# A change to a kernel

A Trainium2 kernel in raw Bass. Each change is traced through the code before it is run; then its result is given, and at the end why.

## The inputs

The reference program's inputs, by name, type and shape:

~~~text
x: float32 [12500, 256]
src: int32 [200000]
dst: int32 [200000]
L0_gnn_eps: float32 [1]
L0_gnn_W1: float32 [256, 512]
L0_gnn_b1: float32 [512]
L0_gnn_W2: float32 [512, 256]
L0_gnn_b2: float32 [256]
L0_gnn_gamma: float32 [256]
L0_gnn_beta: float32 [256]
L0_ffn_gate_w: float32 [256, 8]
L0_ffn_gate_b: float32 [8]
L0_ffn_w1: float32 [8, 256, 1024]
L0_ffn_b1: float32 [8, 1024]
L0_ffn_w2: float32 [8, 1024, 256]
L0_ffn_b2: float32 [8, 256]
~~~

## The kernel

This version passes the check below. Parts that the changes do not touch are left out, as marked.

~~~python
from contextlib import ExitStack
import numpy as np
import concourse.bass as bass
from concourse import mybir
ALU = mybir.AluOpType
ACT = mybir.ActivationFunctionType
AX = mybir.AxisListType
RMAX = bass.bass_isa.ReduceOp.max
F32 = mybir.dt.float32
F16 = mybir.dt.float16
I32 = mybir.dt.int32
U32 = mybir.dt.uint32
U8 = mybir.dt.uint8
P = 128
N = 12500
D = 256
NE = 200000
NX = 8
F = 1024
CAP = -(-5 * N // (4 * NX))
DK = D // P
# ... lines 22 to 24 left out
QT = 4
QN = QT * P
NQ = -(-N // QN)
NB = NQ * QT
ET = -(-NE // P)
EFULL = NE // P
ETAIL = NE - EFULL * P
GT = 8
RG = 4
NG = -(-ET // (GT * RG)) * RG
EP = NG * GT
PAD_DST = NB * P - QN + 255
SLOTS = QN * -(-CAP // QN)
# ... lines 38 to 44 stand in the diff
SKIP = float(1 << 24)
assert NQ % R5 == 0 and NG % RG == 0 and D == 2 * P and PAD_DST >= N
def walk(engine, stages, count, ring):
    def step(s):
        for stage, lag in stages:
            if 0 <= s - lag < count:
                stage(s - lag, (s - lag) % ring, (s - lag) // ring)
    for s in range(ring):
        step(s)
    with engine.Fori(1, count // ring - 1) as it:
        for j in range(ring):
            for stage, lag in stages:
                stage(it * ring + j - lag, (j - lag) % ring, it if j >= lag else it - 1)
    for s in range(count - ring, count + max(lag for _, lag in stages)):
        step(s)
def wait_count(engine, sem, value, register, step=1):
    if isinstance(value, int):
        engine.wait_ge(sem, value)
    else:
        engine.wait_ge(sem, register)
        engine.reg_add(register, register, step)
def counter(engine, name, start):
    register = engine.alloc_register(name)
    engine.reg_mov(register, start)
    return register
def at(q, n=1):
    return bass.ds(q * n, n)
def kernel_program(nc, x, src, dst, src_tail, dst_tail, eps, W1, b1, W2, b2, gamma, beta, gate_w, gate_b,
                   w1, xb1, w2, xb2, out):
    table = nc.dram_tensor("table", (NB * P, 2 * D), F16, kind="Internal").ap()
    buf = nc.dram_tensor("slot_rows", (NX * SLOTS, ROW), F32, kind="Internal").ap()
    with ExitStack() as whole:
        def keep(name, shape, dt):
            return whole.enter_context(nc.sbuf_tensor(name, shape, dt))
# ... lines 79 to 81 left out
        with ExitStack() as gnn:
            def hold(name, shape, dt):
                return gnn.enter_context(nc.sbuf_tensor(name, shape, dt))
            nodes = hold("nodes", [P, NQ, QT * D], F32)
            src_all = hold("src_all", [P, EP], I32)
            dst_all = hold("dst_all", [P, EP], F32)
            ctl = hold("ctl", [P, NG], I32)
            base = hold("base", [P, NB], F32)
            iota = hold("iota", [P, P], F16)
            stats = hold("stats", [P, DK, NQ * 6], F32)
# ... lines 92 to 97 left out
            stage_norm(nc, x, src, dst, src_tail, dst_tail, eps, W1, b1, W2, b2, gamma, beta, table,
                       ident, onesf, epsc, nodes, src_all, dst_all, ctl, base, iota, W1s, W2s, b1s, b2s, gam, bet)
            stage_edges(nc, table, buf, ident, nodes, src_all, dst_all, ctl, base, iota, stats, W1s, W2s, b1s, b2s)
            stage_route(nc, x, gate_w, gate_b, buf, out, ident, onesf, epsc, nodes, stats, gam, bet)
        stage_experts(nc, buf, w1, xb1, w2, xb2, out, ident)
def stage_norm(nc, x, src, dst, src_tail, dst_tail, eps, W1, b1, W2, b2, gamma, beta, table,
               ident, onesf, epsc, nodes, src_all, dst_all, ctl, base, iota, W1s, W2s, b1s, b2s, gam, bet):
    with ExitStack() as ctx:
        def sb(name, shape, dt):
            return ctx.enter_context(nc.sbuf_tensor(name, shape, dt))
        def sem(name):
            return ctx.enter_context(nc.semaphore(name))
        xin = sb("n_xin", [P, R5, QT, D], F32)
        pair = sb("n_pair", [P, R5, QT, 2 * D], F16)
        st = sb("n_st", [P, R5, QT, 6], F32)
        mv = sb("n_mv", [P, R5, QT, 2], F32)
        sd = sb("n_sd", [P, R5, QT], F32)
        off = sb("n_off", [P, R5, QT], F32)
        epsl = sb("n_epsl", [P, 1], F32)
        rsl = sb("n_rsl", [P, R5, QT], F32)
        selfs = sb("n_selfs", [P, 1], F32)
        epsb = sb("n_epsb", [P, 1], F32)
# ... lines 120 to 129 left out
        s_x = [sem(f"n_x{j}") for j in range(R5)]
        s_tab = [sem(f"n_tab{j}") for j in range(R5)]
        s_pad, s_src, s_dst, s_w, s_eps = sem("n_pad"), sem("n_src"), sem("n_dst"), sem("n_w"), sem("n_eps_in")
        s_self, s_epsc, s_const, s_id = sem("n_self"), sem("n_epsc"), sem("n_const"), sem("n_id")
        s_stat, s_var, s_std, s_rst, s_xn = sem("n_stat"), sem("n_var"), sem("n_std"), sem("n_rst"), sem("n_xn")
        s_hi, s_term, s_lo = sem("n_hi"), sem("n_term"), sem("n_lo")
        s_ext, s_all, s_rng = sem("n_ext_s"), sem("n_all"), sem("n_rng")
        with nc.Block() as block:
            @block.sync
            def _(sp):
                def load(q, j, rnd):
                    if not (isinstance(rnd, int) and rnd == 0):
                        sp.wait_ge(s_lo, q - R5 + 1)
                        sp.wait_ge(s_term, q - R5 + 1)
                    if isinstance(q, int) and q == NQ - 1:
                        sp.dma_start(xin[:, j, 0, :], x[q * QN:q * QN + P, :]).then_inc(s_x[j], 16)
                        sp.dma_start(xin[0:N - q * QN - P, j, 1, :], x[q * QN + P:N, :]).then_inc(s_x[j], 16)
                    else:
                        sp.dma_start(xin[:, j, :, :],
                                     x[at(q, QN), :].rearrange("(t p) d -> p t d", p=P)).then_inc(s_x[j], 16)
                def store(q, j, rnd):
                    sp.wait_ge(s_lo, q + 1)
                    sp.dma_start(table[at(q, QN), :].rearrange("(t p) d -> p t d", p=P),
                                 pair[:, j, :, :]).then_inc(s_tab[j], 16)
                sp.dma_start(epsb[:, :], eps.unsqueeze(0).broadcast_to((P, 1))).then_inc(s_eps, 16)
# ... lines 155 to 163 left out
                with sp.Fori(1, NQ // R5 - 1) as it:
                    for j in range(R5):
                        store(it * R5 + j - R5, j, it - 1)
                        load(it * R5 + j, j, it)
                for q in range(NQ - R5, NQ):
                    store(q - R5, q % R5, q // R5 - 1)
                    load(q, q % R5, q // R5)
                for q in range(NQ - R5, NQ):
                    store(q, q % R5, q // R5)
                for j in range(R5):
                    sp.wait_ge(s_tab[j], 16 * (NQ // R5))
                sp.wait_ge(s_src, 32)
            @block.gpsimd
# ... lines 177 to 183 stand in the diff
                nc.gpsimd.iota(base[:, :], pattern=[[P, NB]], base=0, channel_multiplier=0,
                               allow_small_or_imprecise_dtypes=True).then_inc(s_const, 1)
                nc.gpsimd.iota(iota[:, :], pattern=[[1, P]], base=0, channel_multiplier=0,
                               allow_small_or_imprecise_dtypes=True).then_inc(s_const, 1)
                pool.wait_ge(s_id, 1)
                nc.gpsimd.affine_select(out=ident[:, :], in_=ident[:, :], compare_op=ALU.not_equal, fill=1.0,
                                        base=0, pattern=[[-1, P]], channel_multiplier=1).then_inc(s_id, 1)
                def term(q, j, rnd):
                    wait_count(pool, s_xn, q + 1, normed)
                    nc.gpsimd.tensor_tensor(nodes[:, at(q), :].rearrange("p a b -> p (a b)"),
                                            xin[:, j, :, :].rearrange("p t d -> p (t d)"),
                                            selfs[:, 0:1].broadcast_to((P, QT * D)), ALU.mult).then_inc(s_term, 1)
                def extremes(q, j, rnd):
# ... lines 197 to 199 left out
                                                       ext[:, :, :].rearrange("p a g -> p (a g)"), P,
                                                       RMAX).then_inc(s_all, 1)
                normed = counter(pool, "n_normed", R5 + 1)
                pool.wait_ge(s_self, 1)
                walk(pool, [(term, 0), (extremes, 0)], NQ, R5)
                pool.wait_ge(s_id, 2)
                pool.wait_ge(s_const, 4)
            @block.scalar
            def _(act):
                act.dma_start(W1s[:, :, :], W1.rearrange("(k p) f -> p k f", p=P)).then_inc(s_w, 16)
                act.dma_start(W2s[:, :, :], W2.rearrange("(k p) f -> p k f", p=P)).then_inc(s_w, 16)
                with nc.allow_non_contiguous_dma(reason="small vectors"):
                    for tile, vector in ((b1s, b1), (b2s, b2), (gam, gamma), (bet, beta)):
# ... lines 213 to 219 stand in the diff
                    for t in range(QT):
                        ins = nc.scalar.activation(xin[:, j, t, :], xin[:, j, t, :], ACT.Identity,
                                                   bias=off[:, j, t:t + 1], scale=rsl[:, j, t:t + 1])
                    ins.then_inc(s_xn, 1)
# ... lines 224 to 238 stand in the diff
                    if isinstance(q, int) and q == NQ - 1:
                        dve.wait_ge(s_x[j], 16 * rnd + 32)
                    else:
                        dve.wait_ge(s_x[j], rnd * 16 + 16)
                    for t in range(QT):
                        ins = nc.vector.bn_stats(st[:, j, t, :], xin[:, j, t, :])
                    ins.then_inc(s_stat, 1)
                    wait_count(dve, s_stat, q + 1, stat_seen)
                    for t in range(QT):
                        ins = nc.vector.bn_aggr(mv[:, j, t, :], st[:, j, t, :])
                    ins.then_inc(s_var, 1)
                def norm(q, j, rnd):
                    dve.wait_ge(s_std, q + 1)
                    nc.vector.reciprocal(rsl[:, j, :], sd[:, j, :]).then_inc(s_rst, 1)
                    dve.wait_ge(s_rst, q * 2 + 1)
                    nc.vector.scalar_tensor_tensor(out=off[:, j, :], in0=mv[:, j, :, 0], scalar=-1.0,
# ... lines 255 to 263 stand in the diff
                    if q == 3:
                        dve.wait_ge(s_dst, 32)
                        nc.vector.tensor_copy(dst_all[:, :], dsti[:, :]).then_inc(s_rng, 1)
                        dve.wait_ge(s_rng, 1)
                        by_group = dst_all[:, :].rearrange("p (g t) -> p g t", t=GT)
                        nc.vector.tensor_reduce(low_of[:, :], by_group, AX.X, ALU.min).then_inc(s_ext, 1)
                        nc.vector.tensor_reduce(ext[:, 1, :], by_group, AX.X, ALU.max).then_inc(s_ext, 1)
                        dve.wait_ge(s_ext, 2)
                        nc.vector.tensor_scalar(ext[:, 0, :], low_of[:, :], -1.0, None, ALU.mult).then_inc(s_ext, 1)
                    if q == NQ - R5:
                        link = [1]
                        def then(ins):
# ... lines 276 to 279 left out
                        nc.vector.tensor_scalar(blki[:, 0, :], allx[:, 0, :], -1.0, None, ALU.mult).then_inc(s_rng, 1)
# ... lines 281 to 291 left out
                        then(nc.vector.tensor_scalar(packed[:, 0, :], blks[:, 1, :], 128.0, 128.0, ALU.mult, ALU.add))
                        then(nc.vector.scalar_tensor_tensor(out=packed[:, 1, :], in0=sfs[:, :], scalar=16384.0,
                                                            in1=packed[:, 0, :], op0=ALU.mult, op1=ALU.add))
                        nc.vector.tensor_tensor(ctl[:, :], packed[:, 1, :], blks[:, 0, :], ALU.add)
                walk(dve, [(stat, 0), (norm, 1), (low, 2), (ranges, 0)], NQ, R5)
def stage_edges(nc, table, buf, ident, nodes, src_all, dst_all, ctl, base, iota, stats, W1s, W2s, b1s, b2s):
    with ExitStack() as ctx:
        def sb(name, shape, dt):
            return ctx.enter_context(nc.sbuf_tensor(name, shape, dt))
        def psum(name, shape, dt):
            return ctx.enter_context(nc.psum_tensor(name, shape, dt))
        def sem(name):
            return ctx.enter_context(nc.semaphore(name))
# ... lines 305 to 313 stand in the diff
        zero = sb("e_zero", [P, ZR * ROW], F32)
        sums = psum("e_sums", [P, 2, 2 * D], F32)
        turned = psum("e_turned", [P, DK, QN], F32)
        up = psum("e_up", [P, 2, QN], F32)
        down = psum("e_down", [P, DK, QN], F32)
# ... lines 319 to 328 stand in the diff
            def _(sp):
                sp.wait_ge(s_zero, 1)
                with sp.Fori(0, NX * SLOTS // (P * ZR)) as c:
                    sp.wait_ge(s_got[0], c * (16 * GT) + 16 * GT)
                    sp.dma_start(buf[at(c, P * ZR), :].rearrange("(p r) d -> p (r d)", p=P),
                                 zero[:, :]).then_inc(s_zeroed, 16)
                sp.wait_ge(s_zeroed, 16 * (NX * SLOTS // (P * ZR)))
            @block.gpsimd
            def _(pool):
                free = pool.alloc_register("free")
                have = pool.alloc_register("have")
                pool.reg_mov(free, 1)
                pool.reg_mov(have, 1)
                nc.gpsimd.memset(zero[:, :], 0.0).then_inc(s_zero, 1)
                with pool.Fori(0, NG // RG) as it:
                    for r in range(RG):
                        pool.wait_ge(s_free, free)
                        pool.reg_add(free, free, 1)
                        nc.gpsimd.tensor_copy(idx[:, r, :], src_all[:, at(it * RG + r, GT)]).then_inc(s_idx, 1)
                        pool.wait_ge(s_idx, have)
                        pool.reg_add(have, have, 1)
                        for t in range(GT):
                            pool.indirect_dma_start(
                                got[:, r, t, :], None, table,
                                bass.IndirectOffsetOnAxis(ap=idx[:, r, t:t + 1], axis=0)).then_inc(s_got[r], 16)
            @block.tensor
            def _(pe):
# ... lines 356 to 370 stand in the diff
                            pe.wait_ge(s_mid, q * H1C + c - 1)
                        for k in range(DK):
                            ins = nc.tensor.matmul(up[:, c % 2, :], W1s[:, k, c * P:(c + 1) * P], hT[:, k, :],
                                                   start=(k == 0), stop=(k == DK - 1))
                        ins.then_inc(s_up, 1)
                    pe.wait_ge(s_mid, q * H1C + H1C)
                    for c in range(DK):
                        for k in range(H1C):
# ... lines 379 to 384 stand in the diff
                        first = pe.snap(word % 128)
                        end = pe.snap((word // 128) % 128)
                        whole = pe.snap(word // 16384)
                        pe.wait_ge(s_got[r], it * (16 * GT) + 16 * GT)
                        with pe.Fori(first, end):
                            half = pe.snap(turn) % 2
                            pe.wait_ge(s_hot, turn)
# ... lines 392 to 410 stand in the diff
                        nc.scalar.activation(mid[:, c, :], up[:, c % 2, :], ACT.Relu,
                                             bias=b1s[:, c:c + 1]).then_inc(s_mid, 1)
                    act.wait_ge(s_down, q + 1)
                    for c in range(DK):
                        nc.scalar.activation(
                            nodes[:, at(q), c * QN:(c + 1) * QN].rearrange("p a b -> p (a b)"), down[:, c, :],
                            ACT.Identity, bias=b2s[:, c:c + 1]).then_inc(s_h2, 1)
                with act.Fori(0, NQ) as q:
                    mlp(q)
            @block.vector
            def _(dve):
                turn = dve.alloc_register("turn")
                done = dve.alloc_register("done")
                last = dve.alloc_register("last")
# ... lines 425 to 442 stand in the diff
                with dve.Fori(0, NG // RG) as it:
                    for r in range(RG):
                        word = dve.value_load(ctl[0:1, at(it * RG + r)], min_val=0, max_val=1 << 20)
                        first = dve.snap(word % 128)
                        end = dve.snap((word // 128) % 128)
                        whole = dve.snap(word // 16384)
# ... lines 449 to 462 stand in the diff
                            half = dve.snap((dve.snap(turn) + 1) % 2)
# ... lines 464 to 491 stand in the diff
            return ctx.enter_context(nc.sbuf_tensor(name, shape, dt))
        def psum(name, shape, dt):
            return ctx.enter_context(nc.psum_tensor(name, shape, dt))
        def sem(name):
            return ctx.enter_context(nc.semaphore(name))
        bnv = sb("r_bnv", [P, DK, 2], F32)
        bns = sb("r_bns", [P, DK], F32)
        bnr = sb("r_bnr", [P, DK], F32)
        scale = sb("r_scale", [P, DK], F32)
        ms = sb("r_ms", [P, DK], F32)
        shift = sb("r_shift", [P, DK], F32)
        gw = sb("r_gw", [P, DK, NX], F32)
# ... lines 504 to 507 left out
        xin = sb("r_xin", [P, R5, QT, D], F32)
        row = sb("r_row", [P, R5, QT, ROW], F32)
        hbn = sb("r_hbn", [P, DK, QN], F32)
        xn = sb("r_xn", [P, QT, D], F32)
        xT = sb("r_xT", [P, DK, QN], F32)
        st = sb("r_st", [P, R5, QT, 6], F32)
        mv = sb("r_mv", [P, R5, QT, 2], F32)
        sd = sb("r_sd", [P, R5, QT], F32)
# ... lines 516 to 519 left out
        hot = sb("r_hot", [P, QT, NX], F32)
# ... lines 521 to 529 left out
        back = psum("r_back", [P, DK, QN], F32)
        logit = psum("r_logit", [P, QT, NX], F32)
        count = psum("r_count", [P, QT, NX], F32)
        s_gw, s_const, s_tri, s_rows, s_bn = sem("r_gw_s"), sem("r_const"), sem("r_tri_s"), sem("r_rows"), sem("r_bn")
        s_bnsd = sem("r_bnsd")
        s_x = [sem(f"r_x{j}") for j in range(R5)]
        s_out = [sem(f"r_out{j}") for j in range(R5)]
        s_scat = [sem(f"r_scat{j}") for j in range(R5)]
        s_hbn, s_turn, s_x2, s_var, s_std, s_rstd, s_xn, s_back, s_xT, s_logit = (
            sem("r_hbn_s"), sem("r_turn"), sem("r_x2_s"), sem("r_var"), sem("r_std"), sem("r_rstd"), sem("r_xn_s"),
            sem("r_back_s"), sem("r_xT_s"), sem("r_logit_s"))
        s_stat, s_hotv, s_hot, s_count, s_slotv, s_slot, s_node = (
            sem("r_stat"), sem("r_hotv"), sem("r_hot_s"), sem("r_count_s"), sem("r_slotv"), sem("r_slot_s"),
            sem("r_node_s"))
        with nc.Block() as block:
            @block.sync
            def _(sp):
                sp.dma_start(gw[:, :, :], gate_w.rearrange("(k p) e -> p k e", p=P)).then_inc(s_gw, 16)
                sp.dma_start(gb[:, :], gate_b.unsqueeze(0).broadcast_to((P, NX))).then_inc(s_gw, 16)
                def load(q, j, rnd):
                    if not (isinstance(rnd, int) and rnd == 0):
                        sp.wait_ge(s_x2, q - R5 + 1)
                    if isinstance(q, int) and q == NQ - 1:
                        sp.dma_start(xin[:, j, 0, :], x[q * QN:q * QN + P, :]).then_inc(s_x[j], 16)
                        sp.dma_start(xin[0:N - q * QN - P, j, 1, :], x[q * QN + P:N, :]).then_inc(s_x[j], 16)
                    else:
                        sp.dma_start(xin[:, j, :, :],
                                     x[at(q, QN), :].rearrange("(t p) d -> p t d", p=P)).then_inc(s_x[j], 16)
                def store(q, j, rnd):
                    sp.wait_ge(s_x2, q + 1)
                    if isinstance(q, int) and q == NQ - 1:
                        sp.dma_start(out[q * QN:q * QN + P, :], row[:, j, 0, 0:D]).then_inc(s_out[j], 16)
                        sp.dma_start(out[q * QN + P:N, :], row[0:N - q * QN - P, j, 1, 0:D]).then_inc(s_out[j], 16)
                    else:
                        sp.dma_start(out[at(q, QN), :].rearrange("(t p) d -> p t d", p=P),
                                     row[:, j, :, 0:D]).then_inc(s_out[j], 16)
                walk(sp, [(load, 0), (store, 3)], NQ, R5)
                for j in range(R5):
                    sp.wait_ge(s_out[j], 16 * (NQ // R5) + (16 if j == (NQ - 1) % R5 else 0))
            @block.gpsimd
            def _(pool):
                ready = counter(pool, "r_ready", R5 + 1)
                nc.gpsimd.memset(row[:, :, :, D + 3:D + 4], 0.0).then_inc(s_rows, 1)
                nc.gpsimd.memset(seen[:, :, :], 0.0).then_inc(s_const, 1)
                nc.gpsimd.iota(rev[:, :], pattern=[[-1, NX]], base=NX, channel_multiplier=0,
                               allow_small_or_imprecise_dtypes=True).then_inc(s_const, 1)
                nc.gpsimd.iota(node1[:, :], pattern=[[P, NB]], base=1, channel_multiplier=1,
                               allow_small_or_imprecise_dtypes=True).then_inc(s_const, 1)
                nc.gpsimd.affine_select(out=tri[:, :], in_=onesf[:, :], compare_op=ALU.is_ge, fill=0.0,
                                        base=0, pattern=[[1, P]], channel_multiplier=-1).then_inc(s_tri, 1)
                bound = pool.to_reg(NX * SLOTS - 1)
                def scatter(q, j, rnd):
                    wait_count(pool, s_slot, q + 1, ready)
                    for t in range(QT):
                        pool.indirect_dma_start(
                            buf, bass.IndirectOffsetOnAxis(ap=slots[:, j, t:t + 1], axis=0), row[:, j, t, :], None,
# ... lines 586 to 588 left out
                for j in range(R5):
                    pool.wait_ge(s_scat[j], 16 * QT * (NQ // R5))
            @block.tensor
            def _(pe):
                def turn(q, j, rnd):
# ... lines 594 to 600 left out
                    ins.then_inc(s_turn, 1)
# ... lines 602 to 610 left out
                def gate(q, j, rnd):
                    pe.wait_ge(s_xT, q + 1)
                    if not (isinstance(q, int) and q == 0):
                        pe.wait_ge(s_hot, q)
# ... lines 615 to 619 left out
                def counts(q, j, rnd):
                    pe.wait_ge(s_hot, q + 1)
# ... lines 622 to 630 left out
            def _(act):
                act.wait_ge(s_bn, 1)
                nc.scalar.activation(bns[:, :], bnv[:, :, 1], ACT.Sqrt, bias=epsc[:, 0:1]).then_inc(s_bnsd, 1)
                act.wait_ge(s_bn, 2)
                def norm(q, j, rnd):
                    if not (isinstance(q, int) and q == 0):
                        act.wait_ge(s_turn, q)
# ... lines 638 to 650 left out
                def std(q, j, rnd):
                    act.wait_ge(s_var, q + 1)
                    nc.scalar.activation(sd[:, j, :], mv[:, j, :, 1], ACT.Sqrt, bias=epsc[:, 0:1]).then_inc(s_std, 1)
                def columns(q, j, rnd):
# ... lines 655 to 657 left out
                    nc.scalar.activation(xT[:, :, :], back[:, :, :], ACT.Identity).then_inc(s_xT, 1)
                walk(act, [(columns, 3), (rows, 2), (norm, 0), (std, 1)], NQ, R5)
            @block.vector
            def _(dve):
# ... lines 662 to 667 left out
                nc.vector.tensor_tensor(scale[:, :], bnr[:, :], gam[:, :], ALU.mult).then_inc(s_node, 1)
                dve.wait_ge(s_node, 2)
                nc.vector.tensor_tensor(ms[:, :], bnv[:, :, 0], scale[:, :], ALU.mult).then_inc(s_node, 1)
                dve.wait_ge(s_node, 3)
                nc.vector.tensor_tensor(shift[:, :], bet[:, :], ms[:, :], ALU.subtract).then_inc(s_bn, 1)
# ... lines 673 to 676 left out
                def add(q, j, rnd):
                    dve.wait_ge(s_turn, q + 1)
# ... lines 679 to 685 left out
                    nc.vector.tensor_tensor(row[:, j, :, 0:D], turned[:, :, :], xin[:, j, :, :],
                                            ALU.add).then_inc(s_x2, 1)
# ... lines 688 to 690 left out
                    ins.then_inc(s_stat, 1)
                    wait_count(dve, s_stat, q + 1, stat_seen)
# ... lines 693 to 695 left out
                def norm(q, j, rnd):
                    dve.wait_ge(s_std, q + 1)
                    nc.vector.reciprocal(row[:, j, :, D], sd[:, j, :]).then_inc(s_rstd, 1)
# ... lines 699 to 702 left out
                def pick(q, j, rnd):
# ... lines 704 to 719 left out
                    nc.vector.tensor_tensor(hot[:, :, :], rev[:, :].unsqueeze(1).broadcast_to((P, QT, NX)),
                                            best[:, :].unsqueeze(2).broadcast_to((P, QT, NX)),
                                            ALU.is_equal).then_inc(s_hotv, 1)
# ... lines 723 to 725 left out
                    nc.vector.tensor_tensor(seen[:, QT, :], seen[:, QT - 1, :], hot[:, QT - 1, :],
                                            ALU.add).then_inc(s_hot, 1)
                def place(q, j, rnd):
# ... lines 729 to 733 left out
                    dve.wait_ge(s_hot, q + 1)
# ... lines 735 to 738 left out
                    nc.vector.tensor_scalar(over[:, :], pos[:, :], float(CAP), SKIP, ALU.is_gt,
                                            ALU.mult).then_inc(s_slotv, 1)
                    then(5, nc.vector.tensor_scalar(pad[:, :], node1[:, at(q, QT)], float(N), SKIP, ALU.is_gt,
                                                    ALU.mult))
                    nc.vector.tensor_scalar(row[:, j, :, D + 2], node1[:, at(q, QT)], 1.0, None,
                                            ALU.mult).then_inc(s_slotv, 1)
# ... lines 745 to 747 left out
                    nc.vector.tensor_tensor(slots[:, j, :], slot2[:, :], pad[:, :], ALU.add).then_inc(s_slot, 1)
                walk(dve, [(place, 4), (add, 1), (pick, 3), (norm, 1)], NQ, R5)
def stage_experts(nc, buf, w1, xb1, w2, xb2, out, ident):
    with ExitStack() as ctx:
        def sb(name, shape, dt):
            return ctx.enter_context(nc.sbuf_tensor(name, shape, dt))
        def psum(name, shape, dt):
            return ctx.enter_context(nc.psum_tensor(name, shape, dt))
        def sem(name):
            return ctx.enter_context(nc.semaphore(name))
        NS = NX * SG
        R8 = 2 * SG
        RR = 4
# ... lines 761 to 770 left out
        row = sb("x_row", [P, RR, QT, ROW], F32)
# ... lines 772 to 795 left out
        s_row = [sem(f"x_row{j}") for j in range(RR)]
        s_scat = [sem(f"x_scat{j}") for j in range(RR)]
        s_zero, s_first, s_groups, s_w, s_whi, s_split = (
            sem("x_zero"), sem("x_first"), sem("x_groups_s"), sem("x_w"), sem("x_whi"), sem("x_split"))
        s_xn, s_turn, s_xT, s_xlo, s_up, s_mid, s_mlo, s_down, s_exp, s_meta, s_yv, s_res = (
            sem("x_xn_s"), sem("x_turn"), sem("x_xT_s"), sem("x_xlo"), sem("x_up_s"), sem("x_mid_s"), sem("x_mlo"),
            sem("x_down_s"), sem("x_exp"), sem("x_meta"), sem("x_yv"), sem("x_res_s"))
# ... lines 803 to 821 left out
        with nc.Block() as block:
            @block.sync
            def _(sp):
# ... lines 825 to 833 left out
                def fetch(e, h):
                    sp.dma_start(w1f[:, :, :], w1[at(e), :, :].rearrange("a (k p) f -> p (a k) f", p=P)).then_inc(s_w, 16)
                    sp.dma_start(w2f[:, :, :], w2[at(e), :, :].rearrange("a (k p) d -> p (a k) d", p=P)).then_inc(s_w, 16)
                    with nc.allow_non_contiguous_dma(reason="small vector"):
                        sp.dma_start(b1f[:, :], xb1[at(e), :].rearrange("a (c p) -> p (a c)", p=P)).then_inc(s_w, 16)
                    sp.dma_start(b2s[:, h, :], xb2[at(e), :].broadcast_to((P, D))).then_inc(s_w, 16)
                def load(s, j, rnd):
                    if not (isinstance(s, int) and s < RR):
                        sp.wait_ge(s_res, s - RR + 1)
                    sp.dma_start(row[:, j % RR, :, :],
                                 buf[at(s, QN), :].rearrange("(t p) d -> p t d", p=P)).then_inc(s_row[j % RR], 16)
                with nc.allow_non_contiguous_dma(reason="one word of the first slot of each group"):
                    sp.dma_start(first_row[:, :, :], buf.rearrange("(e g n) d -> n e g d", g=SG, n=QN)[0:1, :, :, D + 2]
                                 ).then_inc(s_first, 16)
# ... lines 848 to 850 left out
            def _(pool):
# ... lines 852 to 855 left out
                def low_hidden(s, j, rnd):
                    def work():
                        if not (isinstance(s, int) and s < 2):
                            pool.wait_ge(s_down, s - 1)
                        for c in range(FC):
                            pool.wait_ge(s_mid, s * FC + c + 1)
                            nc.gpsimd.tensor_tensor(midl[:, j % 2, c, :], midf[:, c % MB, :], midh[:, j % 2, c, :],
                                                    ALU.subtract).then_inc(s_mlo, 1)
                    def skip():
                        if not (isinstance(s, int) and s == 0):
                            pool.wait_ge(s_mlo, s * FC)
                        pool.sem_inc(s_mlo, FC)
# ... lines 868 to 880 left out
            def _(pe):
# ... lines 882 to 884 left out
                def turn(s, j, rnd):
# ... lines 886 to 892 left out
                    ins.then_inc(s_turn, 1)
                def product_up(s, j, rnd):
                    h = j // SG
                    def work():
                        pe.wait_ge(s_split, expert(j, rnd) + 1)
                        pe.wait_ge(s_xlo, s + 1)
                        for c in range(FC):
                            cols = slice(c * P, (c + 1) * P)
                            if not (isinstance(s, int) and s == 0 and c < MB):
                                pe.wait_ge(s_mid, s * FC + c + 1 - MB)
# ... lines 903 to 906 left out
                            ins.then_inc(s_up, 1)
                    def skip():
                        if not (isinstance(s, int) and s == 0):
                            pe.wait_ge(s_up, s * FC)
                        pe.sem_inc(s_up, FC)
                    branch(ups, j, work, skip)
                def product_down(s, j, rnd):
                    h = j // SG
                    def work():
# ... lines 916 to 925 left out
                        ins.then_inc(s_down, 1)
                    def skip():
                        if not (isinstance(s, int) and s == 0):
                            pe.wait_ge(s_down, s)
                        pe.sem_inc(s_down, 1)
# ... lines 931 to 933 left out
            def _(act):
                take, branch = group_counts(act)
                mids = act.alloc_register("mids_word")
                def columns(s, j, rnd):
                    act.wait_ge(s_turn, s + 1)
                    if not (isinstance(s, int) and s < 2):
                        act.wait_ge(s_up, s * FC - FC)
                    nc.scalar.activation(xTh[:, j % 2, :, :], turned[:, :, :], ACT.Identity,
                                         scale=X_SCALE).then_inc(s_xT, 1)
                def expo(s, j, rnd):
# ... lines 944 to 946 left out
                    nc.scalar.activation(ex[:, :, :], row[:, j % RR, :, D + 4:ROW], ACT.Exp).then_inc(s_exp, 1)
                def hidden(s, j, rnd):
                    h = j // SG
                    def work():
                        if not (isinstance(s, int) and s < 2):
                            act.wait_ge(s_down, s - 1)
                        act.wait_ge(s_split, expert(j, rnd) + 1)
                        for c in range(FC):
                            act.wait_ge(s_up, s * FC + c + 1)
                            if not (isinstance(s, int) and s == 0 and c < MB):
                                act.wait_ge(s_mlo, s * FC + c + 1 - MB)
                            for m in (midf[:, c % MB, :], midh[:, j % 2, c, :]):
                                ins = nc.scalar.activation(m, up[:, c % MB, :], ACT.Relu, bias=b1s[:, h, c:c + 1],
                                                           scale=MID_SCALE / (X_SCALE * W_SCALE))
                            ins.then_inc(s_mid, 1)
                    def skip():
                        if not (isinstance(s, int) and s == 0):
                            act.wait_ge(s_mid, s * FC)
                        act.sem_inc(s_mid, FC)
                    branch(mids, j, work, skip)
                def split(s, j, rnd):
# ... lines 968 to 970 left out
                    if not (isinstance(s, int) and e == 1):
                        act.wait_ge(s_down, (e - 1) * SG)
# ... lines 973 to 981 left out
            def _(dve):
                dve.wait_ge(s_first, 16)
                nc.vector.tensor_scalar(taken[:, :, :], first_row[:, :, :], 0.5, None, ALU.is_gt).then_inc(s_groups, 1)
                dve.wait_ge(s_groups, 1)
                nc.vector.tensor_reduce(groups[:, :, :].rearrange("p a b -> p (a b)"), taken[:, :, :], AX.X,
                                        ALU.add).then_inc(s_groups, 1)
                dve.wait_ge(s_groups, 2)
                nc.vector.scalar_tensor_tensor(out=words[:, :], in0=groups[:, :, 1], scalar=8.0, in1=groups[:, :, 0],
                                               op0=ALU.mult, op1=ALU.add).then_inc(s_groups, 1)
                take, branch = group_counts(dve)
                ends = dve.alloc_register("ends_word")
                def norm(s, j, rnd):
                    dve.wait_ge(s_row[j % RR], landed(j, rnd) * 16)
                    if not (isinstance(s, int) and s == 0):
                        dve.wait_ge(s_turn, s)
# ... lines 997 to 1018 left out
                def meta(s, j, rnd):
# ... lines 1020 to 1022 left out
                    nc.vector.tensor_reduce(tot[:, :], ex[:, :, :], AX.X, ALU.add).then_inc(s_meta, 1)
                    nc.vector.tensor_scalar(gone[:, :], row[:, j % RR, :, D + 2], 0.5, SKIP, ALU.is_lt,
                                            ALU.mult).then_inc(s_meta, 1)
# ... lines 1026 to 1079 left out
    ins, aps = {}, {}
# ... lines 1081 to 1087 left out
~~~

## The check

Each version is built for the chip and then run in the instruction-level simulator with its race detector on. The run must end, and the outputs must be finite and agree with the reference within bounds. A version can fail by a data race, a semaphore race, a deadlock, NaN or inf, wrong values, a read of memory that it has not written, or a refusal by the build. The simulator fills memory that was never written with NaN and refuses most reads of bytes that still belong to an earlier tile.

## Change 1, to the kernel above

~~~diff
--- before.py
+++ after.py
@@ -38,7 +38,6 @@
 SG = SLOTS // QN
 ROW = D + 12
 R5 = 5
-LOW = 2048.0
 X_SCALE, W_SCALE, MID_SCALE = 2.0 ** 10, 2.0 ** 8, 2.0 ** 4
 EPS = 1e-5
 BIG = 3.4028234663852886e38
@@ -177,7 +176,7 @@
             def _(pool):
                 nc.gpsimd.memset(src_all[:, EFULL:EP], 0).then_inc(s_pad, 1)
                 nc.gpsimd.memset(dsti[:, EFULL:EP], PAD_DST).then_inc(s_pad, 1)
-                nc.gpsimd.memset(epsl[:, :], EPS / LOW**2).then_inc(s_epsc, 1)
+                nc.gpsimd.memset(epsl[:, :], EPS / X_SCALE**2).then_inc(s_epsc, 1)
                 nc.gpsimd.memset(epsc[:, :], EPS).then_inc(s_const, 1)
                 nc.gpsimd.memset(ident[:, :], 0.0).then_inc(s_id, 1)
                 nc.gpsimd.memset(onesf[:, :], 1.0).then_inc(s_const, 1)
@@ -213,7 +212,7 @@
                         act.dma_start(tile[:, :], vector.rearrange("(c p) -> p c", p=P)).then_inc(s_w, 16)
                 def std(q, j, rnd):
                     act.wait_ge(s_var, q + 1)
-                    nc.scalar.activation(sd[:, j, :], mv[:, j, :, 1], ACT.Sqrt, scale=1.0 / LOW**2,
+                    nc.scalar.activation(sd[:, j, :], mv[:, j, :, 1], ACT.Sqrt, scale=1.0 / X_SCALE**2,
                                          bias=epsl[:, 0:1]).then_inc(s_std, 1)
                 def parts(q, j, rnd):
                     act.wait_ge(s_rst, q * 2 + 2)
@@ -224,15 +223,14 @@
                     if not (isinstance(rnd, int) and rnd == 0):
                         act.wait_ge(s_tab[j], rnd * 16)
                     act.wait_ge(s_xn, q + 1)
-                    nc.scalar.activation(pair[:, j, :, 0:D], xin[:, j, :, :], ACT.Identity,
-                                         scale=1.0 / LOW).then_inc(s_hi, 1)
+                    nc.scalar.activation(pair[:, j, :, 0:D], xin[:, j, :, :], ACT.Identity).then_inc(s_hi, 1)
                 act.wait_ge(s_epsc, 1)
                 walk(act, [(std, 0), (parts, 1)], NQ, R5)
                 act.wait_ge(s_w, 96)
             @block.vector
             def _(dve):
                 dve.wait_ge(s_eps, 16)
-                nc.vector.tensor_scalar(selfs[:, :], epsb[:, :], 1.0, 1.0 / LOW, ALU.add,
+                nc.vector.tensor_scalar(selfs[:, :], epsb[:, :], 1.0, 1.0 / X_SCALE, ALU.add,
                                         ALU.mult).then_inc(s_self, 1)
                 stat_seen = counter(dve, "n_stat_seen", R5 + 1)
                 def stat(q, j, rnd):
@@ -255,9 +253,8 @@
                                                    in1=rsl[:, j, :], op0=ALU.mult, op1=ALU.mult).then_inc(s_rst, 1)
                 def low(q, j, rnd):
                     dve.wait_ge(s_hi, q + 1)
-                    nc.vector.scalar_tensor_tensor(
-                        out=pair[:, j, :, D:2 * D], in0=pair[:, j, :, 0:D], scalar=-LOW, in1=xin[:, j, :, :],
-                        op0=ALU.mult, op1=ALU.add).then_inc(s_lo, 1)
+                    nc.vector.tensor_tensor(pair[:, j, :, D:2 * D], xin[:, j, :, :], pair[:, j, :, 0:D],
+                                            ALU.subtract).then_inc(s_lo, 1)
                 def ranges(q, j, rnd):
                     if not isinstance(q, int):
                         return
@@ -305,9 +302,7 @@
         ZR = 8
         got = sb("e_got", [P, RG, GT, 2 * D], F16)
         idx = sb("e_idx", [P, RG, GT], I32)
-        rel = sb("e_rel", [P, GT], F16)
         hot = sb("e_hot", [P, 2, GT, P], F16)
-        part = sb("e_part", [P, D], F32)
         hrow = sb("e_hrow", [P, QT, D], F32)
         hT = sb("e_hT", [P, DK, QN], F32)
         mid = sb("e_mid", [P, H1C, QN], F32)
@@ -319,10 +314,10 @@
         s_flush = sem("e_flush")
         s_free, s_idx, s_zero, s_zeroed = sem("e_free"), sem("e_idx_s"), sem("e_zero_s"), sem("e_zeroed")
         s_got = [sem(f"e_got{r}") for r in range(RG)]
-        s_rel, s_hot, s_sum, s_part, s_add = sem("e_rel_s"), sem("e_hot_s"), sem("e_sum"), sem("e_part_s"), sem("e_add")
-        s_hrow, s_turn, s_hT, s_up, s_mid, s_down, s_h2, s_stat = (
+        s_hot, s_sum, s_add = sem("e_hot_s"), sem("e_sum"), sem("e_add")
+        s_hrow, s_turn, s_hT, s_up, s_mid, s_down, s_h2 = (
             sem("e_hrow_s"), sem("e_turn"), sem("e_hT_s"), sem("e_up_s"), sem("e_mid_s"), sem("e_down_s"),
-            sem("e_h2"), sem("e_stat"))
+            sem("e_h2"))
         blocks_of = nodes[:, :, :].rearrange("p q (t d) -> p (q t) d", d=D)
         with nc.Block() as block:
             @block.sync
@@ -356,15 +351,19 @@
                 turn = pe.alloc_register("turn")
                 done = pe.alloc_register("done")
                 pe.reg_mov(turn, 1)
+                made = pe.alloc_register("made")
                 pe.reg_mov(done, 0)
+                pe.reg_mov(made, 0)
                 pe.sem_inc(s_free, RG)
-                def mlp(q):
+                pe.sem_inc(s_turn, 1)
+                def transposes(q):
                     pe.wait_ge(s_hrow, q + 1)
                     for k in range(DK):
                         for t in range(QT):
                             ins = nc.tensor.transpose(turned[:, k, t * P:(t + 1) * P],
                                                       hrow[:, t, k * P:(k + 1) * P], ident[:, :])
                     ins.then_inc(s_turn, 1)
+                def products(q):
                     pe.wait_ge(s_hT, q + 1)
                     for c in range(H1C):
                         if c >= 2:
@@ -379,6 +378,9 @@
                             ins = nc.tensor.matmul(down[:, c, :], W2s[:, k, c * P:(c + 1) * P], mid[:, k, :],
                                                    start=(k == 0), stop=(k == H1C - 1))
                     ins.then_inc(s_down, 1)
+                def quad(number):
+                    return nc.s_assert_within(number, 0, NQ - 1,
+                                              skip_runtime_bounds_check_because="stage_norm packs it")
                 with pe.Fori(0, NG // RG) as it:
                     for r in range(RG):
                         word = pe.value_load(ctl[0:1, at(it * RG + r)], min_val=0, max_val=1 << 20)
@@ -392,19 +394,26 @@
                             pe.wait_ge(s_add, turn)
                             pe.reg_add(turn, turn, 1)
                             for t in range(GT):
-                                ins = nc.tensor.matmul(sums[:, half, :], hot[:, half, t, :], got[:, r, t, :],
-                                                       start=(t == 0), stop=(t == GT - 1))
+                                for part in range(2):
+                                    ins = nc.tensor.matmul(sums[:, half, 0:D], hot[:, half, t, :],
+                                                           got[:, r, t, part * D:(part + 1) * D],
+                                                           start=(t == 0 and part == 0),
+                                                           stop=(t == GT - 1 and part == 1))
                             ins.then_inc(s_sum, 1)
                         pe.wait_ge(s_sum, turn)
                         pe.sem_inc(s_free, 1)
                         with pe.If(pe.snap(done) < whole):
-                            with pe.Fori(done, whole) as quad_no:
-                                mlp(nc.s_assert_within(quad_no, 0, NQ - 1, skip_runtime_bounds_check_because="stage_norm packs it"))
+                            with pe.Fori(done, whole) as number:
+                                with pe.If(number > 0):
+                                    products(quad(pe.snap(made)))
+                                    pe.reg_add(made, made, 1)
+                                transposes(quad(number))
                         pe.reg_mov(done, whole)
+                products(NQ - 1)
             @block.scalar
             def _(act):
                 def mlp(q):
-                    act.wait_ge(s_turn, q + 1)
+                    act.wait_ge(s_turn, q + 2)
                     nc.scalar.activation(hT[:, :, :], turned[:, :, :], ACT.Identity).then_inc(s_hT, 1)
                     for c in range(H1C):
                         act.wait_ge(s_up, q * H1C + c + 1)
@@ -425,18 +434,25 @@
                 flushed = dve.alloc_register("flushed")
                 dve.reg_mov(turn, 1)
                 dve.reg_mov(done, 0)
+                measured = dve.alloc_register("measured")
                 dve.reg_mov(last, 0)
+                dve.reg_mov(measured, 0)
                 dve.reg_mov(flushed, 1)
-                nc.vector.memset(sums[:, :, :], 0.0).then_inc(s_sum, 1)
+                nc.vector.memset(sums[:, :, 0:D], 0.0).then_inc(s_sum, 1)
                 dve.wait_ge(s_sum, 1)
                 dve.sem_inc(s_add, 1)
-                def add_sums(half, b, s_first, s_second, first_count):
+                def add_sums(half, b):
                     row = blocks_of[:, b, :].rearrange("p a d -> p (a d)")
-                    nc.vector.scalar_tensor_tensor(
-                        out=part[:, :], in0=sums[:, half, D:2 * D], scalar=1.0 / LOW, in1=row,
-                        op0=ALU.mult, op1=ALU.add).then_inc(s_first, 1)
-                    dve.wait_ge(s_first, first_count)
-                    return nc.vector.tensor_tensor(row, sums[:, half, 0:D], part[:, :], ALU.add).then_inc(s_second, 1)
+                    return nc.vector.scalar_tensor_tensor(out=row, in0=sums[:, half, 0:D], scalar=1.0 / X_SCALE,
+                                                          in1=row, op0=ALU.mult, op1=ALU.add)
+                def batch_stats(q, width=QN):
+                    dve.wait_ge(s_h2, q * DK + DK)
+                    for c in range(DK):
+                        nc.vector.bn_stats(stats[:, c, at(q, 6)], nodes[:, at(q), c * QN:c * QN + width].rearrange(
+                            "p a b -> p (a b)"))
+                def quad(number):
+                    return nc.s_assert_within(number, 0, NQ - 1,
+                                              skip_runtime_bounds_check_because="stage_norm packs it")
                 def block_no(register):
                     return at(nc.s_assert_within(dve.snap(register), 0, NB - 1,
                                                  skip_runtime_bounds_check_because="stage_norm packs it"))
@@ -449,14 +465,14 @@
                         with dve.Fori(first, end) as number:
                             half, other = dve.snap(dve.snap(turn) % 2), dve.snap((dve.snap(turn) + 1) % 2)
                             b, before = block_no(number), block_no(last)
-                            nc.vector.tensor_scalar(rel[:, :], dst_all[:, at(it * RG + r, GT)], base[:, b],
-                                                    None, ALU.subtract).then_inc(s_rel, 1)
-                            dve.wait_ge(s_rel, turn)
-                            nc.vector.tensor_tensor(
-                                hot[:, half, :, :], iota[:, :].unsqueeze(1).broadcast_to((P, GT, P)),
-                                rel[:, :].unsqueeze(2).broadcast_to((P, GT, P)), ALU.is_equal).then_inc(s_hot, 1)
+                            nc.vector.scalar_tensor_tensor(
+                                out=hot[:, half, :, :],
+                                in0=dst_all[:, at(it * RG + r, GT)].unsqueeze(2).broadcast_to((P, GT, P)),
+                                scalar=base[:, b], in1=iota[:, :].unsqueeze(1).broadcast_to((P, GT, P)),
+                                op0=ALU.subtract, op1=ALU.is_equal).then_inc(s_hot, 1)
                             dve.wait_ge(s_sum, turn)
-                            add_sums(other, before, s_part, s_add, turn)
+                            dve.wait_ge(s_add, turn)
+                            add_sums(other, before).then_inc(s_add, 1)
                             dve.reg_mov(last, number)
                             dve.reg_add(turn, turn, 1)
                         with dve.If(dve.snap(done) < whole):
@@ -464,28 +480,22 @@
                             before = block_no(last)
                             dve.wait_ge(s_sum, turn)
                             dve.wait_ge(s_add, turn)
-                            add_sums(half, before, s_flush, s_flush, flushed)
-                            dve.reg_add(flushed, flushed, 1)
+                            add_sums(half, before).then_inc(s_flush, 1)
                             dve.wait_ge(s_flush, flushed)
                             dve.reg_add(flushed, flushed, 1)
+                            nc.vector.memset(sums[:, :, 0:D], 0.0)
                             with dve.Fori(done, whole) as number:
-                                q = nc.s_assert_within(number, 0, NQ - 1,
-                                                       skip_runtime_bounds_check_because="stage_norm packs it")
+                                q = quad(number)
+                                dve.wait_ge(s_turn, q + 1)
                                 nc.vector.tensor_scalar(hrow[:, :, :].rearrange("p t d -> p (t d)"),
                                                         nodes[:, at(q), :].rearrange("p a b -> p (a b)"),
                                                         1.0, None, ALU.mult).then_inc(s_hrow, 1)
-                                dve.wait_ge(s_turn, q + 1)
-                            nc.vector.memset(sums[:, :, :], 0.0)
+                                with dve.If(number > 1):
+                                    batch_stats(quad(dve.snap(measured)))
+                                    dve.reg_add(measured, measured, 1)
                         dve.reg_mov(done, whole)
-                with dve.Fori(0, NQ - 1) as q:
-                    dve.wait_ge(s_h2, q * DK + DK)
-                    for c in range(DK):
-                        nc.vector.bn_stats(stats[:, c, at(q, 6)],
-                                           nodes[:, at(q), c * QN:(c + 1) * QN].rearrange("p a b -> p (a b)"))
-                dve.wait_ge(s_h2, NQ * DK)
-                for c in range(DK):
-                    nc.vector.bn_stats(stats[:, c, (NQ - 1) * 6:NQ * 6],
-                                       nodes[:, NQ - 1, c * QN:c * QN + N - (NQ - 1) * QN])
+                batch_stats(NQ - 2)
+                batch_stats(NQ - 1, N - (NQ - 1) * QN)
 def stage_route(nc, x, gate_w, gate_b, buf, out, ident, onesf, epsc, nodes, stats, gam, bet):
     with ExitStack() as ctx:
         def sb(name, shape, dt):
~~~

### Trace

1. Diff in order.
 - `LOW` goes. `epsl`, the `std` scale and `selfs` now use `X_SCALE` = 1024.
 - `pair` hi becomes a plain cast of `xin`, and lo becomes `xin - hi`.
 - `rel` and `part` go, with `s_rel`, `s_part` and `s_stat`.
 - PE: new register `made`, `pe.sem_inc(s_turn, 1)`, and `mlp` split into `transposes` and `products`. Both fp16 parts accumulate in `sums[:, half, 0:D]`, and `products(NQ - 1)` closes the stream.
 - ACT: waits `s_turn` for `q + 2`.
 - DVE: `measured` is added, `hot` takes one instruction and `add_sums` takes one. The flush memset moves before the `hrow` loop, and `batch_stats` runs inside that loop.

2. Scaling. `sd` = sqrt(var/2^20 + EPS/2^20), so `rsl` = 1024/sqrt(var+EPS) and `xin` holds 1024 times the normalized value. A value of 6 gives 6144, far below the fp16 maximum. Near 6144 the fp16 spacing is 4, so lo is at most 2 and keeps its own 11 bits. `selfs` = (1+eps)/1024 restores the self term, and `scalar=1.0 / X_SCALE` restores the sum of hi and lo. Scales agree.

3. `low` waits `s_hi` for q+1, the increment of the ACT instruction that wrote hi. `xin` was final at `s_xn`, which ACT waited for. The `tensor_tensor` has F32 and F16 inputs in SBUF and an F16 output, all [128,4,256] from partition 0. Nothing illegal there.

4. `hot`: (dst - base) == iota, with `base[:, b]` a [P,1] F32 scalar. All inputs start in partition 0, so the quadrant hazard of the Vector page does not arise. `dst_all`, `base` and `iota` come from the earlier stage. Does overwriting `hot[:, half]` at turn k meet the matmuls of turn k-2? In turn k-1 DVE waited `s_sum` >= k-1; since the first memset gives 1, that means k-2 matmul turns are done. Closed.

5. Matmuls: 16 per turn, with `start` only at t=0, part=0 and `stop` only at t=7, part=1. Each half of `sums` is 512 F32 = 2048 bytes, one bank. PE at turn k writes bank k%2 while DVE reads bank (k-1)%2. Before reusing bank k%2 PE waits `s_add` >= k, set by the add of turn k-1 that read it. No bank clash. Columns D:2D are neither written nor read any more.

6. Normal-turn adds. Turn 1: `s_hot` 1, `s_sum` >= 1 and `s_add` >= 1 are met, and the zeroed bank 0 is added to block 0; `s_add` becomes 2. Turn 2 waits `s_add` >= 2, so the read of the `nodes` row follows the previous add. A middle turn 50 waits for 50 likewise. The new `dve.wait_ge(s_add, turn)` takes over the ordering the `s_part` wait used to give.

7. The MLP pipeline. PE sets `s_turn` to 1. q=0: DVE passes `s_turn` >= 1 and writes `hrow`; PE skips products, transposes, `s_turn` = 2; ACT passes 2 and writes `hT`. q=1: DVE waits 2, PE runs products(0), then transposes(1). `turned` is free since products(0) waited `s_hT` >= 1. q=24: products(23), transposes(24), then products(24) at the end. `hT` is rewritten only after transposes(q+1), which come after products(q) on PE; PE completes matmuls in order. `up` is guarded by the kept `s_mid` waits. `down` is rewritten after `s_hT` for q+1, which ACT issues after its reads of `down`. No cycle.

8. `batch_stats`: numbers 2..24 measure 0..22, then 23 and 24 follow with width 212 for the last. For number n, products(n-2) ran before transposes(n-1), and DVE has already waited for `s_turn` >= n+1. So `s_h2` >= 2(n-2)+2 will be met. No deadlock, and all 25 entries get written.

9. The flush. `s_flush` counts 1, 2, 3 with `flushed`, so `hrow` reads finished rows and the memset follows the completed read of the bank. Can PE touch `sums` during the memset? All matmuls are finished by `s_sum` >= turn, and the next need a later `s_hot`. Closed on the PE side.

10. Who orders the moved memset before DVE's own next read? Let turn be k at the flush. DVE waited `s_sum` >= k and `s_add` >= k there. Then `nc.vector.memset(sums[:, :, 0:D], 0.0)` is issued with no increment. The loop's first trip waits `s_turn` >= q+1, met by transposes(q-1), whose `hrow` predates the memset. `batch_stats` waits for `s_h2` of quad q-2, older still. With one quad finishing, no later trip exists.

11. Next group, still turn k: `hot` is written with an increment of `s_hot`, which DVE never waits for. `dve.wait_ge(s_sum, turn)` and `dve.wait_ge(s_add, turn)` ask for the same k that both already held before the memset. Then `add_sums(other, before)` reads `sums[:, other, 0:D]`, which the memset wrote. No wait in this path depends on anything completed after the memset.

12. Did the earlier form cover this? There `dve.wait_ge(s_rel, turn)` waited for a DVE instruction issued after the memset, before the read. That wait left with `rel`. The Trainium skill's "VectorE: DVE Perf Modes" says the DRAIN does not make a same-engine read-after-write safe without a semaphore, though one intervening op removes the stale read it measured. Intervening `hrow` and `hot` instructions may therefore give right numbers on silicon, but they are no wait. The kernel itself waits for each other DVE product before reading it.

13. Remaining: the row `last` is rewritten with zero added after a flush. Whether that quad can already be finished depends on how `whole` is packed, which is left out. SBUF use falls.

14. Weighing: values, counts and the PE/ACT pipeline hold. The one unordered pair is the flush memset of `sums` and the first `add_sums` of the next group on DVE, reached after the first finished quad on every schedule. A detector requiring a semaphore between same-engine write and read should report a data race; if it credits queue order or the intervening instructions, the version would pass.

Verdict before the run: it fails with a data race (chance of passing: 35 in 100).

### Result

The version failed with a data race.

~~~text
RaceCondition: Single-core race (core 0)
READ(e_sums) without proper synchronization with prior op WRITE(e_sums) which is DVE instruction #389, but this READ is only synchronized with DVE instructions through #388.
Prior Instruction I-2442 : DVE Memset out=[dt.float32@e_sums_set:[[1024, 128], [512, 2], [1, 256]]] mode=Const constant=0 
Current Instruction I-1900 : DVE TensorScalarPtr out=[dt.float32@nodes_set:R[DVE_tmp_1898][[25600, 128], [1, 256]]] in=[dt.float32@e_sums_set:R[DVE_tmp_1909][[1024, 128], [1, 256]], 0.0009765625, dt.float32@nodes_set:R[DVE_tmp_1898][[25600, 128], [1, 256]]] op0=AluOpType.mult reverse0=False op1=AluOpType.add reverse1=False apply_transpose=False is_tensor_scalar_addr=False is_scalar_tensor_tensor=True is_tensor_tensor_scan=False negate_second_output=False  update:S[e_add]++1
~~~

## Trying a fix

Steps 10 to 12 found this: WRITE(e_sums), DVE instruction #389, is the flush memset I-2442; READ I-1900 is the next `add_sums`, synchronized only through #388. The memset needs its own counted wait on `s_flush`, whose register `flushed` already follows that semaphore.

~~~diff
--- before.py
+++ after.py
@@ -484,5 +484,7 @@
                             dve.wait_ge(s_flush, flushed)
                             dve.reg_add(flushed, flushed, 1)
-                            nc.vector.memset(sums[:, :, 0:D], 0.0)
+                            nc.vector.memset(sums[:, :, 0:D], 0.0).then_inc(s_flush, 1)
+                            dve.wait_ge(s_flush, flushed)
+                            dve.reg_add(flushed, flushed, 1)
                             with dve.Fori(done, whole) as number:
                                 q = quad(number)
~~~

The first flush now counts `s_flush` 1 for the add and 2 for the memset, and `flushed` moves to 3; later flushes continue by two. The wait needs only the DVE's own memset, so it adds no cycle. The remaining risk is a later fault hidden by the early stop, in `batch_stats` or the split `products` and `transposes`; their counts and buffer reuse trace cleanly, so a pass is likely. Chance of passing: 85 in 100.

The patched version passed the check.

The pass confirms that the flush memset was the one fault the check met, and that the added increment and register step keep `s_flush` and `flushed` in step; the patched version was not run on a chip. The patch cures the fault for the check and keeps the change whole. The try is too strict where it says that the memset needs its own counted wait: a wait, before the read, on a DVE compute instruction issued after the memset also covers it, as the `s_rel` wait did. The new wait and its `dve.reg_add` could also stand after the quad loop, inside the same `dve.If`.

## Why change 1 failed

The rule comes from the message: before a DVE read the check wants a wait or an explicit drain that covers the earlier DVE write of the same bytes. In the passing kernel `dve.wait_ge(s_rel, turn)` waited for a DVE instruction issued after the memset and before the read. The Trainium skill's VectorE page says that DRAIN alone does not make such a read safe, but it measured one intervening DVE op as enough, and the `hrow` and `hot` instructions intervene here.

On a chip. Only the checker objects to this; by the code and the pages no harm to the result on a chip follows (not run).

The trace in hindsight. Steps 10 to 12 decided it. Step 6 is false where it credits the `s_part` wait with ordering the read of the `nodes` row: in the old `add_sums` that wait came after the instruction that reads the row. The `s_rel` wait, on an instruction issued after the previous add, gave that order, so it covered the row as well as the memset, and the new `s_add` wait replaces it for the row only. The result settles the doubt left in step 14: between a DVE write and a later DVE read of the same bytes the detector credits neither queue order nor intervening instructions. Step 13's doubt about rewriting row `last` rested on left-out packing lines. The patched version keeps that access, so its run met no race there, which settles nothing for other inputs or for the chip.

To carry over. When a DVE temporary and its semaphore wait are fused away, list every earlier DVE write that this wait also covered. Check that some wait before the next read of those bytes needs a count reached only after that write has completed, especially for a memset without an increment.
